# A change to a kernel

A Trainium2 kernel in Tile. Each change is traced through the code before it is run; then its result is given, and at the end why.

## The inputs

From the reference program:

~~~python
kernel_name = 'mk_sandwich_d1_jaxref_r4_e464f4'
def setup_inputs(seed: int=0):
    np.random.seed(seed)
    _w = jnp.asarray
    def _L0_attn_setup():
        import jax, jax.numpy as jnp
        import numpy as np
        EPS = 1e-06
        N_HEADS = 16
        def _stable_softmax(x):
            x_max = jax.lax.stop_gradient(jnp.max(x, axis=-1, keepdims=True))
            exp_x = jnp.exp(jnp.clip(x - x_max, -50.0, 50.0))
            return exp_x / (jnp.sum(exp_x, axis=-1, keepdims=True) + EPS)
        key = jax.random.key(seed)
        k1, k2, k3 = jax.random.split(key, 3)
        B, S, D = (2, 512, 256)
        x = jax.random.normal(k1, (B, S, D), dtype=jnp.float32)
        Wqkv = jax.random.normal(k2, (3 * D, D), dtype=jnp.float32) * 0.02
        Wout = jax.random.normal(k3, (D, D), dtype=jnp.float32) * (0.02 / np.sqrt(2))
        return {'x': x, 'Wqkv': Wqkv, 'Wout': Wout}
    _L0_attn_in = _L0_attn_setup()
    def _L0_ffn_setup():
        import jax, jax.numpy as jnp
        import numpy as np
        D_IN, D_HID = (256, 1024)
        def _ternary(key, shape):
            return jax.random.randint(key, shape, -1, 2).astype(jnp.float32)
        def _tlin(x, w, s):
            return jnp.einsum('bsi,oi->bso', x, w) * s
        key = jax.random.key(seed)
        ks = jax.random.split(key, 12)
        inv = lambda fan: 1.0 / np.sqrt(fan).astype(np.float32)
        return {'x': jax.random.normal(ks[0], (4, 512, D_IN), dtype=jnp.float32), 'w1_w': _ternary(ks[1], (D_HID, D_IN)), 'w1_s': jax.random.uniform(ks[2], (D_HID,), dtype=jnp.float32) * inv(D_IN), 'w2_w': _ternary(ks[3], (D_HID, D_IN)), 'w2_s': jax.random.uniform(ks[4], (D_HID,), dtype=jnp.float32) * inv(D_IN), 'h1_w': _ternary(ks[5], (D_HID, D_HID)), 'h1_s': jax.random.uniform(ks[6], (D_HID,), dtype=jnp.float32) * inv(D_HID), 'h2_w': _ternary(ks[7], (D_HID, D_HID)), 'h2_s': jax.random.uniform(ks[8], (D_HID,), dtype=jnp.float32) * inv(D_HID), 'w3_w': _ternary(ks[9], (D_IN, D_HID)), 'w3_s': jax.random.uniform(ks[10], (D_IN,), dtype=jnp.float32) * inv(D_HID)}
    _L0_ffn_in = _L0_ffn_setup()
    _d = {'L0_attn_x': _L0_attn_in['x'], 'L0_attn_Wqkv': _L0_attn_in['Wqkv'], 'L0_attn_Wout': _L0_attn_in['Wout'], 'L0_ffn_w1_w': _L0_ffn_in['w1_w'], 'L0_ffn_w1_s': _L0_ffn_in['w1_s'], 'L0_ffn_w2_w': _L0_ffn_in['w2_w'], 'L0_ffn_w2_s': _L0_ffn_in['w2_s'], 'L0_ffn_h1_w': _L0_ffn_in['h1_w'], 'L0_ffn_h1_s': _L0_ffn_in['h1_s'], 'L0_ffn_h2_w': _L0_ffn_in['h2_w'], 'L0_ffn_h2_s': _L0_ffn_in['h2_s'], 'L0_ffn_w3_w': _L0_ffn_in['w3_w'], 'L0_ffn_w3_s': _L0_ffn_in['w3_s']}
    _x0 = _d['L0_attn_x']
    _d['L0_attn_x'] = jax.random.normal(jax.random.fold_in(jax.random.key(seed), 1), (4, 1024, 256), dtype=_x0.dtype)
    del _x0
    return _d
~~~

## The kernel

This version passes the check below. Parts that the changes do not touch are left out, as marked.

~~~python
import math
from collections import deque
from contextlib import ExitStack
import concourse.bass as bass
import concourse.tile as tile
from concourse import mybir
from concourse.masks import make_identity
from concourse._compat import with_exitstack
F32 = mybir.dt.float32
F32R = mybir.dt.float32r
BF16 = mybir.dt.bfloat16
I32 = mybir.dt.int32
# ... lines 13 to 17 left out
HEADS = 16
DH = 16
SLOT = 32
HPG = P // SLOT
NG = HEADS // HPG
PARTS = 4
ROWS = PARTS * DH
RING = 8
TURN = 3
# ... lines 27 to 34 left out
NQ = 512
WIDE = 1024
TPQ = NQ // P
SLOTS = 4
@with_exitstack
def tile_attention_ffn_block(ctx: ExitStack, tc: tile.TileContext, x, wqk, wv, wo, w1, w1s, w2, w2s, h1, h1s, h2, h2s, w3, w3s, out):
    nc = tc.nc
    B, S, D = x.shape
    bad = ctx.enter_context(tc.tile_pool(name="flag", bufs=1)).tile([1, 1], I32, name="bad")
    tile_fast(tc, x, wqk, wv, wo, w1, w1s, w2, w2s, h1, h1s, h2, h2s, w3, w3s, out, bad)
    failed = nc.values_load(bad[0:1, 0:1], min_val=0, max_val=1 << 24)
# ... lines 46 to 54 stand in the diff
        self.minus_half = const.tile([P, TPQ], F32, name="minus_half")
        nc.vector.memset(self.minus_half, -0.5)
    def gather(self, tiles, i0=0, mv=None):
        nc = self.nc
        if mv is None:
            mv = self.small.tile([P, TPQ, 2], F32, tag="mv", name="mv", bufs=self.bufs)
        for i, t in enumerate(tiles):
            st = self.small.tile([P, 6], F32, tag="st", name="st", bufs=self.bufs)
# ... lines 63 to 72 left out
    def stats(self, tiles):
        return self.root(self.gather(tiles), len(tiles))
# ... lines 75 to 86 left out
def tile_fast(ctx: ExitStack, tc: tile.TileContext, x, wqk, wv, wo, w1, w1s, w2, w2s, h1, h1s, h2, h2s, w3, w3s, out, bad):
    nc = tc.nc
    B, S, D = x.shape
    HID = w1.shape[1]
    DC = D // P
    HC = HID // P
    NT = S // P
    NH = S // NQ
    HPT = P // DH
    GPT = HPT // HPG
    const = ctx.enter_context(tc.tile_pool(name="const", bufs=1))
    xpool = ctx.enter_context(tc.tile_pool(name="x", bufs=1))
    small = ctx.enter_context(tc.tile_pool(name="small", bufs=3))
    dram = ctx.enter_context(tc.tile_pool(name="rounded", bufs=1, space=bass.MemoryType.DRAM))
    shuffle = ctx.enter_context(tc.tile_pool(name="shuffle", bufs=2, space=bass.MemoryType.DRAM))
    xs = [xpool.tile([P, NT, D], F32, tag=f"x{b}", name=f"x{b}") for b in range(B)]
    assert EARLY == NH * P
    def pieces(h, view):
        t, n = NH + (TPQ - 1) * h, TPQ * h
        return (slice(n, n + 1), view[:, h : h + 1, :]), (slice(n + 1, n + TPQ), view[:, t : t + TPQ - 1, :])
    def load_x(b, halves=range(NH)):
        view = x[b].rearrange("(t p) d -> p t d", p=P)
        for h in halves:
            for at, tokens in pieces(h, view):
                nc.sync.dma_start(out=xs[b][:, at, :], in_=tokens)
# ... lines 112 to 124 left out
    counts = sum(w.shape[0] * w.shape[1] for w in weights.values()) // (P * WIDE)
# ... lines 126 to 133 left out
    ps = ctx.enter_context(tc.tile_pool(name="ps", bufs=3, space=PSUM))
    ps_acc = ctx.enter_context(tc.tile_pool(name="ps_acc", bufs=1, space=PSUM))
    ps_misc = ctx.enter_context(tc.tile_pool(name="ps_misc", bufs=1, space=PSUM))
    with ExitStack() as actx, ExitStack() as rctx:
        aw = actx.enter_context(tc.tile_pool(name="aw", bufs=1, side="right"))
# ... lines 139 to 154 left out
        def load_rest():
# ... lines 156 to 159 left out
            rest = [load_half(2, h) for h in range(NH)]
# ... lines 161 to 167 left out
        cq = {(w, m, k): keep.tile([P, S], F32R, name=f"c{'qk'[w]}{m}{k}") for w in range(2) for m in range(DC) for k in ("hi", "lo")}
        cv = aw.tile([P, NT, D], F32, name="cv")
        stacks = {(w, i, u): keep.tile([P, S], F32R, name=f"s{'qk'[w]}{i}{u}") for w in range(2) for i in range(2) for u in range(2)}
        vaug = []
# ... lines 172 to 176 left out
        on = [aw.tile([P, DC, NQ // SLOT, SLOT], F32, name=f"on{h}") for h in range(NH)]
# ... lines 178 to 182 left out
        work = actx.enter_context(tc.tile_pool(name="work", bufs=2, side="right"))
        def misc(name):
            return ps_misc.tile([P, NQ], F32, tag="misc", name=name)
        def round_weights(n, c):
# ... lines 187 to 196 left out
            return [Step(load, 2, False), Step(cast, 4, False)]
        made_factors = [0]
        def round_corners(n, c, x):
            st = {}
            half = NQ // 2
# ... lines 202 to 206 left out
            def store(r, k0, k1):
                nc.gpsimd.dma_start(
                    out=factors[n][k0:k1, :, c, x * half : (x + 1) * half].rearrange("k p n -> p k n").bitcast(F32),
                    in_=r.bitcast(F32).rearrange("p (k n) -> p k n", n=half)[:, : k1 - k0],
                )
            def plain():
                r = work.tile([P, WIDE], F32R, tag="wr", name="wr", bufs=1)
                nc.gpsimd.tensor_copy(r[:, 0:half], st["w"][:, 0:half])
                nc.gpsimd.tensor_copy(r[:, half : 3 * half], st["w"][:, 2 * half : 4 * half])
                store(r, 0, 3)
            def sums():
                r = work.tile([P, WIDE], F32R, tag="wr", name="wr", bufs=1)
                s1, s2, s3, s4 = (r[:, k * half : (k + 1) * half] for k in range(4))
                a11, a21, a12, a22 = (st["w"][:, k * half : (k + 1) * half] for k in range(4))
# ... lines 221 to 226 left out
            return [Step(load, 2, False), Step(plain, 3, False), Step(sums, 1, False)]
        def by_slots(o, w, i, **flags):
            for j in range(0, P, SLOT):
                nc.tensor.matmul(o[j : j + SLOT, :], w[:, j : j + SLOT], i, **flags)
# ... lines 231 to 234 left out
        def prologue(b, space, copy):
# ... lines 236 to 239 left out
                def run():
                    st["mv", h] = norms.gather(rows(h)[i : i + 2], i, st.get(("mv", h)))
                return run
            def root(h):
                def run():
                    st["ln", h] = norms.root(st["mv", h])
                return run
            def apply(h, i0):
                def run():
                    if i0 == 0:
                        st["xn"] = work.tile([P, TPQ, D], F32, tag="xn", name="xn", bufs=1)
                    for i in range(i0, i0 + 2):
                        norms.apply(st["xn"][:, i, :], rows(h)[i], st["ln", h], i)
                return run
            def transposes(h, c):
                def run():
                    if h == c == 0:
                        st["xT"] = work.tile([P, DC, S], F32, tag="xT", name=f"xT_{b}", bufs=1)
                    pt = space(f"pt_{b}_{h}_{c}")
                    for i in range(TPQ):
                        nc.tensor.transpose(pt[:, i * P : (i + 1) * P], st["xn"][:, i, c * P : (c + 1) * P], ident)
# ... lines 261 to 279 stand in the diff
                    nc.vector.scalar_tensor_tensor(lo, pp, scale, hi.bitcast(F32), ALU.mult, ALU.subtract)
                return run
            def squares(w, m, h):
                def run():
                    sq = st["sq", w, m] = work.tile([P, NQ], BF16, tag="sq", name="sq", bufs=2)
                    hi = cq[w, m, "hi"][:, h * NQ : (h + 1) * NQ].bitcast(F32)
                    nc.vector.tensor_mul(sq, hi, hi)
                return run
            def total(m):
                def run():
                    if m == 0:
                        st["norm"] = work.tile([P, NT], F32, tag="norm", name=f"norm_{b}", bufs=2)
                        st["sum"] = work.tile([P, DC], F32, tag="sum", name="sum", bufs=2)
                        st["sum2"] = work.tile([P, DC], BF16, tag="sum2", name="sum2", bufs=2)
                    t = st["sum"][:, m : m + 1]
                    nc.vector.tensor_reduce(t, cq[1, m, "hi"].bitcast(F32), AX.X, ALU.add)
                    nc.gpsimd.tensor_tensor(st["sum2"][:, m : m + 1], t, t, ALU.mult)
                return run
            def bound(m, h):
                def run():
                    pn = space(f"pn_{b}_{m}_{h}")
                    for w in range(2):
                        nc.tensor.matmul(pn[SLOT * (2 * m + w) : SLOT * (2 * m + w + 1), :], heads_bf, st["sq", w, m], start=True, stop=True)
                    own = slice(2 * SLOT * m, 2 * SLOT * (m + 1))
                    nc.vector.tensor_reduce(st["norm"][own, TPQ * h : TPQ * (h + 1)], pn[own, :].rearrange("p (t n) -> p t n", n=P), AX.X, ALU.max)
# ... lines 305 to 310 left out
            def flag():
                pr = space(f"pr_{b}")
                for i in range(2):
                    nc.tensor.matmul(pr[0:1, i * P : (i + 1) * P], st["kinds"][:, i : i + 1], ident, start=True, stop=True)
                for m in range(DC):
                    nc.tensor.matmul(pr[0:1, 2 * P + SLOT * m : 2 * P + SLOT * (m + 1)], st["sum2"][:, m : m + 1], heads_bf, start=True, stop=True)
# ... lines 317 to 322 left out
                    nc.vector.tensor_mul(bounds[:, i].rearrange("p (m n) -> p m n", m=DC), qs[:, i], top.rearrange("p (m n) -> p m n", m=DC))
                most = work.tile([1, 2], F32, tag="most", name="most", bufs=1)
                nc.vector.tensor_reduce(most, bounds, AX.X, ALU.max)
                k = counts + 2 * b
                for i, limit in enumerate((SAFE, math.log(S / FULL))):
                    limit = 0.98 * limit * limit * S * S / (1 + SPREAD)
# ... lines 329 to 336 stand in the diff
                for h in range(NH):
                    flags[m] += [Step(squares(w, m, h), 1, False, work=1) for w in range(2)] + [Step(bound(m, h), 1, work=1)]
            flags[-1] += [Step(gauge, 0, False, work=0.4), Step(flag, 1, work=2)]
            return norm, xt, qk, v, flags
        def copies(g, w, c0=0, c1=S):
            m, i = g // GPT, g % 2
            def copy(u, j, n):
                def run(queue):
                    k = "hi" if (j // 2 == 0 if w == 0 else j % 2 == 0) else "lo"
                    r = (g % GPT) * HPG * DH + (2 * u + n) * DH
                    o = n * ROWS + j * DH
                    queue.dma_start(out=stacks[w, i, u][o : o + DH, c0:c1].bitcast(F32), in_=cq[w, m, k][r : r + DH, c0:c1].bitcast(F32))
                return run
            return [copy(u, j, n) for u in range(2) for j in range(PARTS) for n in range(2)]
        def few(run_all, n):
            def some(part):
                return lambda: [run() for run in part]
            return [Step(some(run_all[i : i + n]), 1, False) for i in range(0, len(run_all), n)]
        def stack(b, g):
            outstanding.append((b, g))
            def done():
                stacked[g % 2] = b, g
                outstanding.remove((b, g))
            steps = few([lambda copy=copy: copy(nc.sync) for w in (1, 0) for copy in copies(g, w)], 4 if g < GPT or later["qk1"] == b else 6)
            steps[0].ready = lambda: g < GPT or later["qk1"] == b
            return steps + [Step(done, 0, False)]
        def slots(b, g, t0=0, t1=NT):
            def run():
                nc.gpsimd.tensor_copy(
                    vaug[g % 2][:, t0:t1, :, 0:DH], cv[:, t0:t1, HPG * DH * g : HPG * DH * (g + 1)].rearrange("p t (h e) -> p t h e", e=DH)
                )
                slotted[g % 2] = b, g, t1
            return run
        stacked, slotted, outstanding = [None] * 2, [None] * 2, []
        tiles = [(b, g, h, c, u) for b in range(B) for g in range(NG) for h in range(NH) for c in range(NT) for u in range(2)]
        def pair(k):
# ... lines 373 to 389 stand in the diff
                tops[b, g, h] = work.tile([P, 2, 2, P], F32, tag="top", name="top")
            if c:
                top = tops[b, g, h]
                nc.vector.tensor_max(top, top if c > 1 else pair(k - 2)[:, :, :, 0:P], pair(k)[:, :, :, 0:P])
        def quotients(g, h, em, o):
            o = o.rearrange("p (j s) -> p j s", s=SLOT)
            den = small.tile([P, NQ // SLOT], F32, tag="den", name="den")
            n = P // SLOT
# ... lines 398 to 401 left out
            nc.vector.tensor_mul(on[h][:, g // GPT, :, e : e + DH], o[:, :, 0:DH], den.unsqueeze(2).to_broadcast([P, NQ // SLOT, DH]))
        def divide(g, h, o, top):
            there = shuffle.tile([HPG, P, P], F32, tag="top", name="top_d")
            folded = work.tile([P, P // SLOT, P], F32, tag="folded", name="folded", bufs=1)
            nc.sync.dma_start(out=there.rearrange("i k q -> k i q"), in_=top.rearrange("p u n q -> p (u n) q"))
            def back():
                nc.sync.dma_start(out=folded, in_=there.rearrange("i (k s) q -> (i k) s q", s=P // SLOT))
# ... lines 409 to 412 left out
            def run():
                em = small.tile([P, P // SLOT], F32, tag="em", name="em")
                nc.vector.tensor_reduce(em, folded[:, 1].rearrange("p (j k) -> p j k", k=SLOT), AX.X, ALU.max)
                quotients(g, h, em, o)
            return [Step(back, 2, False), Step(fold, 2, False, work=1.2), Step(run, 1, False, work=1.4)]
        def divide_last(g, h, o, top):
            def run():
                turned = work.tile([P, P // SLOT, P], F32, tag="folded", name="turned", bufs=1)
                flat, n = top.rearrange("p u n q -> p (u n q)"), HPG * P // SLOT
                nc.vector.transpose(turned.rearrange("p s q -> p (s q)"), flat)
                nc.vector.tensor_reduce(flat[:, 0:n], turned.rearrange("p s (j k) -> p (s j) k", k=SLOT), AX.X, ALU.max)
                parts = flat[0:SLOT, n : n + n * P // SLOT].rearrange("p (k n) -> p k n", n=n)
                for k in range(P // SLOT):
                    nc.vector.tensor_copy(parts[:, k], flat[SLOT * k : SLOT * (k + 1), 0:n])
                most = flat[0:SLOT, P : P + n]
                nc.vector.tensor_reduce(most, parts.rearrange("p k n -> p n k"), AX.X, ALU.max)
                most = most.rearrange("p (i j) -> p i j", i=HPG)
                em = small.tile([P, P // SLOT], F32, tag="em", name="em")
                for i in range(HPG):
                    nc.vector.tensor_copy(em[SLOT * i : SLOT * (i + 1), :], most[:, i])
                quotients(g, h, em, o)
            return [Step(run, 1, False)]
        def ending(b, h, copy):
            st = {}
            def transposes(c):
                def run():
                    if c == 0:
                        st["oT"] = work.tile([P, DC, NQ], F32, tag="oT", name=f"oT_{b}_{h}", bufs=1)
                        st["y"] = (both if h else work).tile([P, TPQ, D], F32, tag="y", name=f"y_{b}_{h}", bufs=1)
# ... lines 442 to 452 stand in the diff
                def run():
                    st["mv"] = norms.gather([st["y"][:, j, :] for j in range(i, i + 2)], i, st.get("mv"))
                return run
            def root():
                st["ln"] = norms.root(st["mv"])
            def apply(i0):
                def run():
                    if b == B - 1 and i0 == 0:
                        st["to"] = norms.shift(st["ln"])
                    for i in range(i0, i0 + 2):
                        if b == B - 1:
                            norms.scale(st["y"][:, i, :], st["y"][:, i, :], st["to"], i)
                        else:
                            norms.apply(st["y"][:, i, :], st["y"][:, i, :], st["ln"], i)
                return run
            def residual(i):
                def run():
# ... lines 470 to 476 stand in the diff
            )
            if b < B - 1:
                return steps + [Step(lambda: side.add(tail), 0, False)]
            opened = Step(open_ffn, 0, False)
            opened.ready = lambda: not ends[b, 0][0]
            return steps + ([opened] if h == NH - 1 else []) + tail
# ... lines 483 to 500 stand in the diff
                        if step.tensor:
                            return step
                        at = slot
                        steps.pop(0)
            def next_is_heavy(self):
                step = self.next_tensor(self.slot + 1)
                return step is not None and step.heavy
            def take(self, room=math.inf, spare=0.0):
# ... lines 509 to 520 stand in the diff
                self.tired = heavy
            def flush(self):
                while any(c[0] for c in self.first + self.rest):
                    self.take()
        side = Side()
        accs, tops, ends, later = {}, {}, {}, {"qk1": None}
        def add_flags(steps):
            if later.setdefault("flags", [[]])[0]:
                later["flags"][0].extend(steps)
            else:
                later["flags"] = side.add(steps)
        def begin(b):
            if b + 1 < B:
                norm, xt, qk, v, flags = prologue(b + 1, misc, to_vector)
                def first_made():
                    later["qk"] = b + 1
                    add_flags(flags[0])
                def second_made():
                    later["qk1"] = b + 1
                    add_flags(flags[1])
                steps = norm[0] + norm[1] + xt[0]
                for i, step in enumerate(qk[0][0]):
                    steps += [step, xt[1][i]]
                steps += xt[1][TPQ // 2 :] + qk[0][1]
                for m in range(DC):
                    qk[m][0][0].ready = lambda m=m: not any(at == b and g // GPT == m for at, g in outstanding)
                xt[0][TPQ // 2].ready = lambda: later["qk1"] == later["v"] == b
# ... lines 548 to 554 stand in the diff
        def unit_end(b, g, h):
            o = both.tile([P, NQ], F32, tag="o", name="o", bufs=2)
            nc.vector.transpose(o, accs[b, g, h])
            unit = side.add((divide_last if (b, g) == (B - 1, NG - 1) else divide)(g, h, o, tops[b, g, h]), True)
            if b and not g:
# ... lines 560 to 567 stand in the diff
                return
            n, at = g + 2, b
            if n >= NG:
                n, at = n - NG, b + 1
            if b == B - 1 and g == NG - 2:
                side.add([Step(lambda q=q: load_factor(q), 2 if q else 0, False) for q in range(SLOTS // 2)])
# ... lines 574 to 580 stand in the diff
                side.add(stack(at, n))
            if g == NG - 3 and b + 1 < B:
                later["chain"][0].extend(later["rest"])
            elif g == NG - 3:
                chunks = [(n, [c]) for n in ("w1", "w2") for c in range(DC)]
                loads = [Step(lambda n=n, c=c: load_weights(n, c), 2 if n == "w1" else 1, False) for n, c in chunks]
                loads[0].ready = lambda: not later["flags"][0]
                loads[DC].ready = lambda: not outstanding
                side.add(loads)
                second = prepare(1, to_vector)
                second[-DC].ready = lambda: not outstanding
                side.add([Step(lambda: None, 3, False)] + prepare(0, to_vector) + second)
# ... lines 593 to 598 left out
        halves_of = [(b, h) for b in range(B) for h in range(NH)]
        free = deque()
        ffn = {}
        order = (0, 1, 4, 5, 2, 3, 6)
        def load_weights(n, chunks=None):
            for c in range(len(homes[n])) if chunks is None else chunks:
# ... lines 605 to 611 left out
        def open_ffn():
            actx.close()
            fb = ctx.enter_context(tc.tile_pool(name="fb", bufs=1, side="right", reuse_waits="tile"))
            free.extend((fb, f"b{i}") for i in range(14))
            w3_sb = fb.tile([P, HC, D], F32R, name="w3_sb")
# ... lines 617 to 620 left out
        def norm_steps(tiles, st):
            def gather(i):
                def run():
                    st["mv"] = norms.gather(tiles()[i : i + 2], i, st.get("mv"))
# ... lines 625 to 627 left out
            return [Step(gather(i), 1, False) for i in range(0, TPQ, 2)] + [Step(root, 0, False)]
        def prepare(n, copy):
# ... lines 630 to 633 left out
            def apply(i0):
                def run():
                    if i0 == 0:
                        st["xn"] = both.tile([P, TPQ, D], F32, tag="y", name=f"fxn_{n}", bufs=1)
                        if b:
                            st["to"] = norms.shift(st["ln"])
                    for i in range(i0, i0 + 2):
                        (norms.scale if b else norms.apply)(st["xn"][:, i, :], rows()[i], st["to" if b else "ln"], i)
                return run
            def transposes(c):
                def run():
                    pt = misc(f"fpt_{n}_{c}")
                    for i in range(TPQ):
                        nc.tensor.transpose(pt[:, i * P : (i + 1) * P], st["xn"][:, i, c * P : (c + 1) * P], ident)
                    hi, lo = (t[:, c, :] for t in x_in[h])
                    copy(hi, pt)
                    nc.vector.tensor_sub(lo, pt, hi.bitcast(F32))
                return run
            return norm_steps(rows, st) + [Step(apply(i), 1, False) for i in range(0, TPQ, 2)] + [Step(transposes(c), 1 if c else 2) for c in range(DC)]
        class Half:
            def __init__(self, name, dtype=F32):
                self.at = free.popleft()
                self.t = self.at[0].tile([P, 2, NQ], dtype, tag=self.at[1], name=name, bufs=1)
            def release(self):
                free.append(self.at)
        class Operand:
            def __init__(self, raw, drop=()):
                self.raw, self.hi, self.lo, self.drop = raw, [None] * 2, [None] * 2, drop
# ... lines 662 to 682 left out
                    p = ps.tile([P, 2, NQ], F32, tag="big", name="pg")
# ... lines 684 to 694 left out
        class Layer:
            def __init__(self, x, corner, low):
                self.x = x
                self.b11, self.b21, self.b22, self.b12 = (x[at] for at in ((0, 0), (1, 0), (1, 1), (0, 1)))
                self.t2 = []
                self.moving = [corner, low] + [Operand(raw, True) for raw in (self.t2, self.b12, self.b21, self.b11, self.b22)]
                self.moving[2].drop = False
                self.out = {}
# ... lines 703 to 705 left out
                def run():
                    self.t2.append(Half("t2"))
                    subtract(self.t2[i], self.b22[i], self.b11[i])
                return run
            def make4(self, i):
                def run():
                    subtract(self.b21[i], self.b21[i], self.t2[i])
                    self.t2[i].release()
# ... lines 714 to 720 left out
            def run(self, q, scale, extra, early):
                out, at = self.out, {}
                hi, lo = self.high, self.low
                steps = {
# ... lines 725 to 739 left out
                def space(r):
                    at[r] = ps.tile([P, 2, NQ], F32, tag="big", name="ph")
                    return at[r]
# ... lines 743 to 771 left out
                first = {}
# ... lines 773 to 800 left out
        class Tail:
            def __init__(self, b, h, z):
                self.b, self.n, self.h, self.z, self.mv = b, h * TPQ, h, z, None
# ... lines 804 to 829 left out
                    p = ps.tile([P, 2, NQ], F32, tag="big", name="pz")
# ... lines 831 to 866 left out
        class Checks:
            def __init__(self):
                self.blocks = [(w, c, rows_at_once[n]) for n, w in weights.items() for c in range(0, w.shape[0] // P, rows_at_once[n])]
                self.loaded = self.made = self.seen = 0
                self.st = {}
# ... lines 872 to 884 left out
            def run(self):
                k = self.seen
                if k < self.made:
                    nc.vector.scalar_tensor_tensor(self.st[k], self.st[k], 1.0, self.st["i", k], ALU.mult, ALU.not_equal, accum_out=misses[:, k : k + 1])
                    self.seen += 1
                    self.load()
# ... lines 891 to 895 left out
            def run():
                pn = misc("pn")
                nc.tensor.matmul(pn[0:1, 0:1], st["total"], ones, start=True, stop=True)
                nc.vector.tensor_copy(bad, pn[0:1, 0:1])
# ... lines 900 to 903 left out
        def feed_forward():
            chain = ends[B - 1, NH - 1]
            checks = Checks()
            tails = {}
            def split(o, i):
# ... lines 909 to 920 left out
            def checked(steps, casts, runs):
                for g in casts:
                    steps[g].append(checks.cast)
                for g in runs:
                    steps[g].insert(0, checks.run)
            for b in range(B):
                last = b == B - 1
                x = {}
                for at in ((0, 0), (1, 0), (0, 1), (1, 1)):
                    x[at] = []
                corner, low = Operand(x[0, 0]), Operand(x[1, 0])
                one = Layer(x, corner, low)
                steps = {g: [] for g in range(NH * HC)}
                if b == 0:
                    for g in steps:
                        steps[g].append(side.take)
                    steps[7].append(lambda: until(lambda: "fb" in ffn))
                for g, runs in tails.items():
                    steps[g] += runs
                for g, runs in (
                    (7 if b == 0 else 6, split(corner, 0)), (8 if b == 0 else 7, split(corner, 1)), (9, split(low, 0)), (11, split(low, 1)),
                    (12, [one.t1(0)]), (14, [one.make2(0)]),
                ):
                    steps[g] += runs
                if b == 1:
                    steps[6] += [checks.load, checks.load]
                if b == 1:
                    checked(steps, (11,), (13,))
                elif b:
                    checked(steps, (1, 6, 11), (3, 8, 13))
                gated(x, steps)
# ... lines 952 to 954 left out
                if b == 0:
                    for g in range(3, 12):
                        extra[g].append(side.take)
                if b:
                    checked(extra, (3, 4, 10), (5, 6, 12))
                if not last:
                    prepared(extra, prepare(2 * b + 2, to_scalar))
                if b == 0:
                    extra[5].insert(0, lambda: until(lambda: not chain[0]))
                y = one.run(q, scales["h1"], extra, early)
                until(lambda: not chain[0])
# ... lines 966 to 969 left out
                if not last:
                    prepared(extra, prepare(2 * b + 3, to_scalar))
                else:
                    for g, step in zip((8, 9), judge()):
                        extra[g].append(step.run)
                early[12] += split(ops[1, 1], 0)
                early[13] = split(ops[1, 1], 1)
                extra[13] += split(ops[0, 1], 0)
                emit([two.t1(0), two.make2(0)])
                two.run(q + 7, scales["h2"], extra, early)
                tails = finish(b, ops, {0: split(ops[0, 1], 1)})
            assert checks.seen == len(checks.blocks)
            side.flush()
        alone = True
        def first_space(name):
            return ps.tile([P, 2, NQ], F32, tag="big", name=name)[:, 0, :] if alone else misc(name)
        def first_copy(*args):
            (to_scalar if alone else to_vector)(*args)
        norm, xt, qk, v, flags = prologue(0, first_space, first_copy)
        queues = [nc.scalar] + [nc.gpsimd, nc.sync] * 3 + [nc.gpsimd]
        idle = misc("idle")
        for _ in range(WARM):
            nc.tensor.matmul(idle, zeros[:, 0:P], zeros, start=True, stop=True)
        normalise = [steps[: TPQ // 2] for steps in xt]
        for step in norm[0] + normalise[0] + norm[1]:
            step.run()
        for h in range(NH):
            for step in xt[h][TPQ // 2 :]:
                step.run()
# ... lines 999 to 1005 stand in the diff
                    for step in normalise[h + 1]:
                        step.run()
        stacked[0] = 0, 0
        v[0].run()
        alone = False
        load_x(1)
        early = [v[1], Step(slots(0, 0, 0, NT // 2), 0, False)]
        side.add(early + v[2:] + [Step(slots(0, 0), 0, False), Step(slots(0, 1), 0, False)] + sum(qk[1], []) + [Step(lambda: later.update(qk1=0, v=0), 0, False), Step(lambda: add_flags(flags[0] + flags[1]), 0, False)])
# ... lines 1014 to 1020 stand in the diff
                exponentials(k)
                made = k + 1
# ... lines 1023 to 1042 stand in the diff
                    if n < len(tiles):
                        break
# ... lines 1045 to 1051 stand in the diff
            load_factor(q)
        rctx.close()
        fa = ctx.enter_context(tc.tile_pool(name="fa", bufs=1, reuse_waits="tile"))
        free.extend((fa, f"a{i}") for i in range(8))
        feed_forward()
@with_exitstack
def tile_general(ctx: ExitStack, tc: tile.TileContext, x, wqk, wv, wo, w1, w1s, w2, w2s, h1, h1s, h2, h2s, w3, w3s, out):
    nc = tc.nc
    B, S, D = x.shape
    HID = w1.shape[1]
    DC = D // P
    HC = HID // P
    NT = S // P
    NH = S // NQ
    const = ctx.enter_context(tc.tile_pool(name="gconst", bufs=1))
    small = ctx.enter_context(tc.tile_pool(name="gsmall", bufs=3))
    work = ctx.enter_context(tc.tile_pool(name="gwork", bufs=2))
    one = ctx.enter_context(tc.tile_pool(name="gone", bufs=1))
    ps = ctx.enter_context(tc.tile_pool(name="gps", bufs=2, space=PSUM))
    ps_acc = ctx.enter_context(tc.tile_pool(name="gps_acc", bufs=1, space=PSUM))
    ps_misc = ctx.enter_context(tc.tile_pool(name="gps_misc", bufs=2, space=PSUM))
# ... lines 1073 to 1075 left out
    extra = ident.rearrange("p (i j) -> p i j", j=SLOT)[:, :, DH]
# ... lines 1077 to 1082 left out
    sel_head = const.tile([HEADS, HEADS, SLOT], F32, name="sel_head")
    nc.vector.tensor_copy(sel_head, ident[0:HEADS, 0:HEADS].unsqueeze(2).to_broadcast([HEADS, HEADS, SLOT]))
    negmax = const.tile([P, TPQ, P], F32, name="negmax")
    nc.vector.memset(negmax, 0.0)
    vaug = const.tile([P, NT, HEADS, SLOT], F32, name="gvaug")
    nc.gpsimd.memset(vaug, 0.0)
    nc.gpsimd.memset(vaug[:, :, :, DH : DH + 1], 1.0)
    wqk_sb = const.tile([P, DC, 2, NG, P], F32, name="gwqk")
    wv_sb = const.tile([P, DC, D], F32, name="gwv")
    wo_sb = const.tile([P, NG, D], F32, name="gwo")
    w3_sb = const.tile([P, HC, D], F32, name="gw3")
    w3s_sb = const.tile([P, D], F32, name="gw3s")
# ... lines 1095 to 1103 left out
    def misc(name):
        return ps_misc.tile([P, NQ], F32, tag="misc", name=name)
    def rows(t, h):
        return [t[:, i, :] for i in range(h * TPQ, (h + 1) * TPQ)]
    def transposed(o, src):
        st = norms.stats(src)
        pts = [misc("gpt") for _ in range(DC)]
        for i, t in enumerate(src):
            xn = work.tile([P, D], F32, tag="xn", name="gxn")
# ... lines 1113 to 1118 left out
        st = norms.stats([y[:, i, :] for i in range(TPQ)])
# ... lines 1120 to 1122 left out
    def attend(xb, h, g, k, q):
        for i in range(HPG):
            r = slice(SLOT * i, SLOT * i + DH)
            for t in range(TPQ):
                s = ps.tile([P, 2, NQ], F32, tag="big", name="gm")
# ... lines 1128 to 1135 left out
        acc = ps_acc.tile([P, NQ], F32, tag="acc", name="gacc")
# ... lines 1137 to 1139 left out
                s = ps.tile([P, 2, NQ], F32, tag="big", name="gs")
# ... lines 1141 to 1152 left out
    def attention(xb):
# ... lines 1154 to 1156 left out
        for t in range(NT):
            pv = misc("gpv")
# ... lines 1159 to 1161 left out
        qk = {}
        for w in range(2):
            for g in range(NG):
                t = qk[w, g] = one.tile([P, NH, NQ], F32, tag=f"qk{w}{g}", name="gqk")
                for h in range(NH):
                    pp = misc("gpp")
# ... lines 1168 to 1173 left out
        for h in range(NH):
# ... lines 1175 to 1186 left out
            for i in range(TPQ):
                py = misc("gpy")
# ... lines 1189 to 1226 left out
def kernel(**inputs):
# ... lines 1228 to 1231 left out
    B, S, D = a["attn_x"].shape
# ... lines 1233 to 1257 left out
~~~

## The check

Each version is built for the chip and then run in the instruction-level simulator with its race detector on. The run must end, and the outputs must be finite and agree with the reference within bounds. A version can fail by a data race, a semaphore race, a deadlock, NaN or inf, wrong values, a read of memory that it has not written, or a refusal by the build. The simulator fills memory that was never written with NaN and refuses most reads of bytes that still belong to an earlier tile. Tile gives a tile its slot at its first write; tiles of one tag take their slots in the order in which the code first writes them, while other ready work may be reordered; a deadlock over slots is found when the kernel is built.

## Change 1, to the kernel above

~~~diff
--- before.py
+++ after.py
@@ -46,9 +46,9 @@
     with tc.If(failed > 0):
         tile_general(tc, x, wqk, wv, wo, w1, w1s, w2, w2s, h1, h1s, h2, h2s, w3, w3s, out)
 class Step:
-    def __init__(self, run, gap=0, tensor=True, heavy=False, work=0):
-        self.run, self.gap, self.tensor, self.heavy, self.work = run, gap, tensor, heavy, work
-        self.ready, self.patient = lambda: True, heavy
+    def __init__(self, run, gap=0, tensor=True, heavy=False, work=0, split=False):
+        self.run, self.gap, self.tensor, self.heavy, self.work, self.split = run, gap, tensor, heavy, work, split
+        self.ready = lambda: True
 class Norms:
     def __init__(self, nc, const, small):
         self.nc, self.small, self.bufs = nc, small, 3
@@ -261,19 +261,26 @@
                     copy(st["xT"][:, c, h * NQ : (h + 1) * NQ], pt)
                 return run
             def values(t0):
-                def run():
-                    pv = space(f"pv_{b}_{t0}").rearrange("p (t d) -> p t d", d=D)
-                    for i in range(2):
+                def run(*parts):
+                    if 0 in parts:
+                        st["pv"] = space(f"pv_{b}_{t0}").rearrange("p (t d) -> p t d", d=D)
+                    pv = st["pv"]
+                    for i in parts:
                         for c in range(DC):
                             by_slots(pv[:, i, :], st["xT"][:, c, (t0 + i) * P : (t0 + i + 1) * P], wv_sb[:, c, :], start=c == 0, stop=c == DC - 1)
-                    copy(cv[:, t0 : t0 + 2, :], pv)
+                    if 1 in parts:
+                        copy(cv[:, t0 : t0 + 2, :], pv)
                 return run
             def project(w, m, h):
-                def run():
-                    pp = space(f"p{w}_{b}_{m}_{h}")
-                    for c in range(DC):
+                def run(*parts):
+                    if 0 in parts:
+                        st["pp"] = space(f"p{w}_{b}_{m}_{h}")
+                    pp = st["pp"]
+                    for c in parts:
                         heads = wqk_sb[:, c, w, HPT * m : HPT * (m + 1), :].rearrange("p h d -> p (h d)")
                         by_slots(pp, heads, st["xT"][:, c, h * NQ : (h + 1) * NQ], start=c == 0, stop=c == DC - 1)
+                    if 1 not in parts:
+                        return
                     hi, lo = (cq[w, m, k][:, h * NQ : (h + 1) * NQ] for k in ("hi", "lo"))
                     scale = 1.0 if w else 1.0 / math.sqrt(DH)
                     to_scalar(hi, pp, scale)
@@ -329,8 +336,8 @@
                     nc.vector.tensor_scalar(misses[0:1, k + i : k + i + 1], most[:, i : i + 1], limit, 0.0, ALU.is_le, ALU.is_equal)
             norm = [[Step(gather(h, i), 1, False, work=1.6) for i in range(0, TPQ, 2)] + [Step(root(h), 0, False, work=0.3)] for h in range(NH)]
             xt = [[Step(apply(h, i), 1, False, work=1.2) for i in range(0, TPQ, 2)] + [Step(transposes(h, c), 1 if c else 2, work=1) for c in range(DC)] for h in range(NH)]
-            qk = [[[Step(project(w, m, h), 1, heavy=True, work=1) for w in (1, 0)] for h in range(NH)] for m in range(DC)]
-            v = [Step(values(t), 1, heavy=b > 0, work=1) for t in range(0, NT, 2)]
+            qk = [[[Step(project(w, m, h), 1, work=1, split=True) for w in (1, 0)] for h in range(NH)] for m in range(DC)]
+            v = [Step(lambda run=values(t): run(0, 1), 1, heavy=b > 0, work=1) for t in range(0, NT, 2)]
             flags = []
             for m in range(DC):
                 flags.append([Step(total(m), 1, False, work=1.7)])
@@ -373,17 +380,20 @@
             return ring[k // 2 % len(ring)]
         def exponentials(k):
             b, g, h, c, u = tiles[k]
-            assert stacked[g % 2] == (b, g)
+            if stacked[g % 2] != (b, g): raise AssertionError(('stack', k, b, g, h, c, stacked))
             s = ps.tile([P, 2, NQ], F32, tag="big", name="s")
             for a in range(2):
                 r = slice(ROWS * a, ROWS * (a + 1))
                 nc.tensor.matmul(s[:, a, :], stacks[1, g % 2, u][r, c * P : (c + 1) * P], stacks[0, g % 2, u][r, h * NQ : (h + 1) * NQ], start=True, stop=True)
             nc.scalar.activation(pair(k)[:, u], s, AF.Exp)
-        def weigh(k, acc):
+        def weigh(k, acc, q0=0, q1=NQ):
             b, g, _, c, _ = tiles[k]
-            assert slotted[g % 2][:2] == (b, g) and c < slotted[g % 2][2]
+            if not( slotted[g % 2][:2] == (b, g) and c < slotted[g % 2][2]): raise AssertionError(('slot', k, b, g, h, c, slotted))
             for i in range(HPG):
-                nc.tensor.matmul(acc[SLOT * i : SLOT * (i + 1), :], vaug[g % 2][:, c, i, :], pair(k)[:, i // 2, i % 2, :], start=c == 0, stop=c == NT - 1)
+                nc.tensor.matmul(
+                    acc[SLOT * i : SLOT * (i + 1), q0:q1], vaug[g % 2][:, c, i, :], pair(k)[:, i // 2, i % 2, q0:q1],
+                    start=c == 0 and q0 == 0, stop=c == NT - 1, skip_group_check=True,
+                )
         def rise(k):
             b, g, h, c, _ = tiles[k]
             if c == 1:
@@ -442,11 +452,15 @@
                     nc.vector.transpose(st["oT"][:, c, :], on[h][:, c].rearrange("p j s -> p (j s)"))
                 return run
             def project(t0):
-                def run():
-                    py = misc(f"py_{b}_{h}_{t0}").rearrange("p (t d) -> p t d", d=D)
-                    for i in range(2):
+                def run(*parts):
+                    if 0 in parts:
+                        st["py"] = misc(f"py_{b}_{h}_{t0}").rearrange("p (t d) -> p t d", d=D)
+                    py = st["py"]
+                    for i in parts:
                         for c in range(DC):
                             by_slots(py[:, i, :], st["oT"][:, c, (t0 + i) * P : (t0 + i + 1) * P], wo_sb[:, c, :], start=c == 0, stop=c == DC - 1)
+                    if 1 not in parts:
+                        return
                     (copy if b == B - 1 else to_scalar)(st["y"][:, t0 : t0 + 2, :], py)
                 return run
             def gather(i):
@@ -470,7 +484,7 @@
                     xr = xs[b][:, h * TPQ + i : h * TPQ + i + 2, :]
                     nc.vector.tensor_add(xr, xr, st["y"][:, i : i + 2, :])
                 return run
-            steps = [Step(transposes(c), 1, False, work=0.7) for c in range(DC)] + [Step(project(t), 2, heavy=True) for t in range(0, TPQ, 2)]
+            steps = [Step(transposes(c), 1, False, work=0.7) for c in range(DC)] + [Step(lambda run=project(t): run(0, 1), 2, heavy=True) for t in range(0, TPQ, 2)]
             tail = (
                 [Step(gather(i), 1, False, work=1.6) for i in range(0, TPQ, 2)] + [Step(root, 0, False, work=0.3)]
                 + [Step(apply(i), 2 if b == B - 1 and not i else 1, False, work=1.2) for i in range(0, TPQ, 2)] + [Step(residual(i), 1, False, work=1) for i in range(0, TPQ, 2)]
@@ -483,18 +497,19 @@
         class Side:
             def __init__(self):
                 self.first, self.rest, self.slot = [], [], 0
-                self.room = 0.0
-                self.tired = False
+                self.room, self.open, self.tired = 0.0, None, False
             def add(self, steps, first=False):
                 chain = [list(steps), self.slot]
                 (self.first if first else self.rest).append(chain)
                 return chain
             def due(self, chain, slot, free):
                 step = chain[0][0] if chain[0] else None
-                if not step or slot - chain[1] < step.gap or step.tensor and not free:
+                if not step or slot - chain[1] < step.gap or step.tensor and not (free and self.open in (None, chain)):
                     return None
-                return step if step.ready() and not (step.patient and self.tired) else None
+                return step if step.ready() and not (step.heavy and self.tired) else None
             def next_tensor(self, slot):
+                if self.open:
+                    return self.open[0][0]
                 for steps, at in self.first + self.rest:
                     steps = list(steps)
                     while step := self.due((steps, at), slot, True):
@@ -509,12 +524,19 @@
                 self.slot += 1
                 free, heavy = True, False
                 step = self.next_tensor(self.slot)
-                self.room = min(self.room, 0.5) + room - (step.work - step.heavy if step else 0)
+                self.room = min(self.room, 0.5) + room - (step.work if step and not step.heavy else 0)
                 for chain in self.first + self.rest:
                     while (step := self.due(chain, self.slot, free)) and (step.tensor or not step.work or self.room > spare):
                         chain[0].pop(0)
                         chain[1] = self.slot
-                        step.run()
+                        if step.split:
+                            step.run(0)
+                            chain[0].insert(0, Step(lambda run=step.run: run(1), 1, work=step.work))
+                            self.open = chain
+                        else:
+                            if step.tensor and self.open is chain:
+                                self.open = None
+                            step.run()
                         free = free and not step.tensor
                         heavy = heavy or step.heavy
                         self.room -= 0 if step.tensor else step.work
@@ -548,7 +570,7 @@
                 v = v + [Step(lambda: later.update(v=b + 1), 0, False)]
                 qk1 = sum(qk[1], [])
                 for step in qk1:
-                    step.gap, step.patient = 2, False
+                    step.gap = 2
                 qk1 = qk1 + [Step(second_made, 0, False)]
                 later["rest"] = [Step(lambda: side.add([Step(lambda: None, 5, False)] + qk1), 0, False)] + v
                 later["chain"] = side.add([Step(lambda: None, 0 if b else 4, False)] + steps + [Step(first_made, 0, False)])
@@ -560,8 +582,6 @@
                 unit[0][-1].ready = lambda: not any(step.tensor for step in ends[b - 1, h][0])
             if g == NG - 1:
                 last = ending(b, h, to_scalar if (b, h) == (B - 1, NH - 1) else to_vector)
-                for step in last:
-                    step.patient = False
                 unit[0].extend(last)
                 ends[b, h] = unit
             if h < NH - 1:
@@ -574,7 +594,7 @@
             if at < B:
                 put = Step(slots(at, n), 0, False)
                 if at > b:
-                    assert later["qk"] == at
+                    if later['qk'] != at: raise AssertionError(('qk', b, g, [len(c[0]) for c in side.first+side.rest]))
                     later["chain"][0].append(put)
                 else:
                     put.run()
@@ -999,7 +1019,7 @@
             for w, step in zip((1, 0), qk[0][h]):
                 if (h, w) == (0, 0):
                     compact(0)
-                step.run()
+                step.run(0, 1)
                 for i, copy in enumerate(copies(0, w, h * NQ, (h + 1) * NQ)):
                     copy(queues[i % len(queues)])
                 if w and h + 1 < NH:
@@ -1014,7 +1034,7 @@
         begin(0)
         side.add(stack(0, 1) + few(load_rest(), 1))
         side.add([s for k in blocks for s in round_weights(*k)] + [s for k in corners for s in round_corners(*k)])
-        made = seen = weighed = 0
+        made = seen = weighed = half = 0
         def make(end):
             nonlocal made
             for k in range(made, min(end, weighed + RING, len(tiles))):
@@ -1023,20 +1043,28 @@
         while weighed < len(tiles):
             n = end = made
             end += TURN
-            before, risen = weighed, seen
+            risen = seen
             make(end)
             if made == len(tiles):
                 n = made
             for k in range(seen, n - 1, 2):
                 rise(k)
                 seen += 2
-            if n - weighed >= 4 and made - weighed + TURN - 2 <= RING and tiles[weighed][3] != NT - 2 and side.next_is_heavy():
-                n = weighed + 2
-            while weighed + 2 <= n:
+            halves = TURN if n - weighed < TURN + 2 else TURN + 1
+            if halves == TURN and made - weighed + half + TURN - 2 <= RING and tiles[weighed][3] != NT - 2 and side.next_is_heavy():
+                halves = TURN - 1
+            side.tired = side.tired or halves > TURN
+            while halves and weighed + 2 <= n:
                 b, g, h, c, _ = tiles[weighed]
-                if c == 0:
+                if c == 0 and not half:
                     accs[b, g, h] = ps_acc.tile([P, NQ], F32, tag="acc", name="acc")
-                weigh(weighed, accs[b, g, h])
+                q0 = NQ // 2 * half
+                q1 = NQ if half or halves > 1 else NQ // 2
+                weigh(weighed, accs[b, g, h], q0, q1)
+                halves -= (q1 - q0) // (NQ // 2)
+                half = int(q1 < NQ)
+                if half:
+                    break
                 weighed += 2
                 if c == NT - 1:
                     unit_end(b, g, h)
@@ -1045,7 +1073,6 @@
             make(end)
             if weighed < len(tiles):
                 left = 2 * (NT - tiles[weighed][3])
-                side.tired = side.tired or weighed - before >= 4
                 room = ROOM - (seen - risen) / 2 - (tiles[weighed][3] == 0)
                 side.take(room, 2.0 if left <= min(4, made - weighed) else 0.0)
         for q in range(SLOTS // 2, SLOTS):
~~~

### Trace

1. The diff, hunk by hunk.
- `Step`: gains `split`, loses `patient`.
- `values`, prologue `project`, ending `project`: take `*parts`; the PSUM tile is kept in `st["pv"]`, `st["pp"]`, `st["py"]` (tag `misc`, one slot, or `big` while `alone`).
- `qk` steps become `split=True`, not heavy; `v` and the ending projections call `run(0, 1)`.
- Asserts become raises; `weigh` takes `q0:q1`, `start=c == 0 and q0 == 0`, `skip_group_check=True` (pool `ps_acc`, one bank).
- `Side`: `open` chain; `due`, `next_tensor`, `take` altered.
- `patient = False` removed for `qk1` and for `last`.
- First-batch `step.run(0, 1)`.
- Main loop: `half`, `halves`, new setting of `side.tired`.

2. Unsplit callers. `run(0, 1)` allocates, loops i or c over 0 and 1, then copies. DC = 256/128 = 2, so `for c in parts` equals `range(DC)`. `v[0].run()` goes through the lambda with no arguments, and the direct `qk[0][h]` loop passes `(0, 1)`. The instructions match the earlier version.

3. Split projection. Part 0 writes `pp` by `by_slots` with `start=True` on four 32-partition quadrants, c = 0. Part 1 adds c = 1 with `stop=True` and then reads `pp`. Can another `misc` tile be written in between and clear the bits or take the slot? `due` refuses a tensor step unless `self.open in (None, chain)`. The users of `misc` in the printed lines (`transposes`, `values`, `project`, `bound`, `flag`, ending `project`, `prepare.transposes`) are all steps with `tensor=True`. The main loop writes only `big` and `acc` tiles, which are live in other banks. All `qk` steps reached through `side` run with `alone` False, so `pp` is `misc`. The inserted step has gap 1, is not heavy and has default `ready`. In the next `take`, `free` stays True until a tensor step runs, and only the open chain may run one, so part 1 runs at once and clears `open`. `st["pp"]` cannot be overwritten, since a second part 0 is a tensor step.

4. Do readers of `cq` move ahead of part 1? `first_made`, `second_made` and `later.update(qk1=0, v=0)` sit behind the `qk` steps in the same chain, and part 1 is inserted at index 0 of that chain. The `ready` guard on `outstanding` is tested at part 0, while `cq` is written in part 1, one slot later. A `stack(b, g)` with `g // GPT == m` added in that slot would be needed: GPT = 8/4 = 2, `outstanding.append` happens when `stack` is called. For m = 0, `stack(0, 1)` is appended just after `begin(0)`, before any `take`, and for later b both stacks of m = 0 are added in the earlier batch. For m = 1, `stack(b, 2)` and `stack(b, 3)` are added at the ends of g = 0 and g = 1; `later["rest"]`, holding `qk1`, is added at `g == NG - 3` = 1 after `stack(at, n)`. No stack of the old batch appears between the parts.

5. Half accumulation in `acc` ([128, 512] fp32, one bank). Case c = 0 split: `q0 = 0, q1 = 256, start=True` for i = 0..3, each on quadrant i. The Trainium skill, "PSUM — Partial Sum Buffer", states that a first matmul clears the written-bits of the whole bank on its quadrants, and that a later matmul without the flag overwrites where the bit is clear. So the second half, `q0 = 256`, `start=False`, overwrites columns 256:512, and c = 1 adds on both halves. Case c = 0 whole: `q0 = 0, q1 = 512`, start set, as before. A second start in the bank would need `q0 == 0` at c = 0 again, but `half = 1` forces `q0 = 256`, and `c == 0 and not half` keeps the same tile. Order: the Trainium skill, "TensorE: Matmul & The Clock Gate", states that matmuls start and finish in program order. The previous reader, `nc.vector.transpose(o, accs[b, g, h])`, is traced in `unit_end` before the next allocation. The group check is what `skip_group_check=True` addresses; its signature is not printed.

6. Loop by hand, TURN = 3, RING = 8. Turn 1: n = 0, make 0..2, no weighing. Turn 2: n = 3, made = 6, `rise(0)`, halves = 3; pair 0 whole (halves 1, weighed 2); 4 <= 3 fails. Turn 3: n = 6, made 9, n − weighed = 4, halves 3: pair 2 whole, pair 4 first half, `half = 1`, break at weighed 4. Turn 4: n = 9, made 12 (cap 4 + 8), n − weighed = 5, halves 4: second half of pair 4, pair 6 whole, then 10 <= 9 fails, weighed 8. Each pair covers 0:512 exactly once. At the end n = 512 and every turn does at least one half, so the loop ends with `half = 0`.

7. Ring reuse. `make` is capped at `weighed + RING`, and `weighed` moves only after the second half, so a half-weighed pair is never overwritten. `rise(k)` at c = 1 reads `pair(k - 2)`: in turn 3 `make` wrote up to k = 8, pair 4, before `rise(2)` reads pair 0. The length of `ring` is in lines left out; these turns produce the same `made` as the old loop (weighed 2, cap 10). With a pending half `weighed` is equal or smaller, which tightens the cap. `rise` covers k < n − 1 before any weighing of pairs with k + 2 <= n, so `tops` is complete at `unit_end`. Stall check: if made = weighed + 8, next n − weighed = 8, halves = 4, progress.

8. Lost `patient = False`. Ending projections are heavy and now wait while `tired`. `tired` is set when `halves > TURN` and reset by `self.tired = heavy` at the end of each `take`. Turns with halves = 3 leave it clear, and `flush` or `until` call `take` repeatedly, so the delay is bounded. A lasting lag of n − weighed >= 5 is drained, as four halves consume four tiles against three made. The ending's read of `on[h]` is done by the light `transposes`, guarded by `not any(step.tensor for step in ends[b - 1, h][0])`.

9. Build-time raises. Splitting adds one slot per projection, eight per batch, and heavy steps may slip. `later['qk'] != at` is tested at the end of g = 2, the chain having started at `begin(b)`: about 96 tiles, 32 takes, minus room limits. The chain holds norm, xt, four projections (eight tensor slots), then `v` appended after `first_made`. `slotted` for the next batch needs `put` behind `v` to run before (b+1, 0). The margin depends on `ROOM`, whose value is left out, so the count cannot be closed exactly; the projections no longer wait on `tired` or cut the weighing rate, which offsets the extra slots.

10. Weighing. No space grows and no new engine or operand kind appears. The riskiest new access is the second-half matmul at c = 0 without start, closed by `start=c == 0 and q0 == 0` clearing the whole bank per quadrant; next is the open `misc` bank, closed by `self.open in (None, chain)`. The remaining risk is a schedule raise at build time from step 9, possible but not shown. The forecast is a pass.

Verdict before the run: it passes the check (chance of passing: 72 in 100).

### Result

The version deadlocked.

~~~text
DeadlockException: Deadlock detected!
Tile oT_0_1_2241 (needed by I-2243, InstStreamTranspose from kernel.py::452) is waiting for a slot of tag 'oT' of pool 'work' (bufs=1); all of that tag's slots are held by oT_0_0_2030.
Tile s_2304 (needed by I-2305, InstMatmult from kernel.py::387) is waiting for a slot of tag 'big' of pool 'ps' (bufs=3); all of that tag's slots are held by s_2283, s_2296, s_2300.
If the tiles on a line above must be live at the same time, raise bufs= for their tag or give some of them another tag.
  line 1281, in kernel: with tile.TileContext(nc) as tc:
~~~

## Trying a fix

The message says that `oT_0_1`, written by the transpose of line 452, waits for the only `oT` slot, held by `oT_0_0`; `s_2304` waits for `big`. `ending(0, 1)` must have started while `ending(0, 0)` still owed a projection. Nominally the first ending reaches its projections 3 and 5 slots after its first transpose, and the second follows 16 tiles later, about 5.3 slots at `TURN = 3`. Removing `step.patient = False` lets `tired` hold those heavy projections, and an open split chain blocks them too; one slipped slot suffices. `take` then goes on to the second chain, whose transpose is not a tensor step. A repair can order the endings; a `ready` on the second's first transpose does so whatever delays the first, and keeps the new pacing.

~~~diff
--- before.py
+++ after.py
@@ -583,4 +583,6 @@
             if g == NG - 1:
                 last = ending(b, h, to_scalar if (b, h) == (B - 1, NH - 1) else to_vector)
+                if h:
+                    last[0].ready = lambda: not any(step.tensor for step in ends[b, h - 1][0])
                 unit[0].extend(last)
                 ends[b, h] = unit
~~~

The second ending can write `oT` only after both projections of the first have been emitted, so the slot's release no longer depends on later code. The first chain comes earlier in `first`, so the guard cannot wait on itself. The new risk is delay: a late second ending holds back the guarded quotient step of the next batch, and with it `folded`, which has one slot. By count a few slots remain, and the build had already traced to its end without a raise. Chance of passing: 73 in 100.

The patched version passed the check.

The run confirms that ordering the two endings suffices; the patched version was not run on a chip. The patch cures the fault for the check and keeps the new pacing. The slot counts of the try leave out the limit that `room` sets on light steps, since the value of `ROOM` is not printed. "one slipped slot suffices" holds only where the endings are 5 slots apart; at 6, two are needed. Whether `tired` or `open` caused the slip was not tested. The first transpose of h = 0 has no guard against the batch before.

## Why change 1 failed

The check's rule for slots decides the case: a tile waits while all slots of its tag are held, and a held tile is released only after all its accesses. Before the change, `for step in last: step.patient = False` kept the projections from waiting on `tired`. Likely, the blocked transpose stops the in-order VectorE queue and so the `Exp` ring. Likely too, the late projection stands behind the waiting matmul of `s_2304` in the order of TensorE, so it cannot run and free `oT_0_0`. The message names the two waits, not the links between them.

On a chip. The build stops while the instructions are being ordered, so no program exists and nothing reaches a chip.

The trace in hindsight. Step 8 went wrong. It saw that the ending projections "are heavy and now wait while `tired`", then closed with "so the delay is bounded". Bounded was taken as harmless. Its claim that a lag of n − weighed >= 5 is drained by four halves is also false when a half is pending: turn 4 of step 6 sets `halves` to 4 and does only three, and with no heavy step next the lag of 5 returns every second turn and sets `tired` again. A turn with halves = 3 does not always leave `tired` clear either, since `self.tired = heavy` sets it after a take that ran a heavy step.

The step checked only `on[h]` and never listed the other tiles that the delayed projections read. The allocation of `st["oT"]` is printed in `ending`, and the endings of both halves make it from separate chains. The guard quoted in step 8 sits under `if b and not g`, so it never applies at b = 0; the patched version adds one between the two halves of each batch. Step 3 checked `self.open` only for what it protects, not for what it delays. Its list of the printed users of `misc` is also incomplete: `idle` is written by plain matmuls outside any chain, and `pn` by a step that `feed_forward` runs directly. Neither does harm, since the first comes before any split projection and the second after all of them. Step 10 ranked the remaining risk as a schedule raise and missed the slot cycle. The loop counts of step 6 hold on recount.

To carry over. When a change to a hand-written step scheduler lets a step slip later, list the tiles that step reads, with the `bufs` of their tags, and check that no first write in another chain that needs one of the slots they hold can be traced before it.
